# Reordering the third and fourth token tiles of the front phase on the Activation, Vector and Tensor queues, with the first steady tile written out by hand

A Trainium2 kernel in raw Bass, reviewed for correctness before it was run.

## The reference

~~~python
import numpy as np
import jax
import jax.numpy as jnp
def _softmax(x, axis=-1):
    return jax.nn.softmax(x, axis=axis)
def _gelu(x):
    return jax.nn.gelu(x, approximate=True)
def _silu(x):
    return jax.nn.silu(x)
def _sigmoid(x):
    return jax.nn.sigmoid(x)
def _layernorm(x, axis=-1, eps=1e-05):
    m = jnp.mean(x, axis=axis, keepdims=True)
    v = jnp.var(x, axis=axis, keepdims=True)
    return (x - m) / jnp.sqrt(v + eps)
def _scatter_add(tgt, idx, src, axis=0):
    return tgt.at[idx].add(src)
def _segment_sum(src, seg, n):
    return jax.ops.segment_sum(src, seg, n)
kernel_name = 'mk_recurrent_d1_jaxref_r2_9564ea'
def setup_inputs(seed: int=0):
    np.random.seed(seed)
    _w = jnp.asarray
    def _L0_attn_setup():
        import jax, jax.numpy as jnp
        import numpy as np
        D_MODEL = 1024
        N_HEADS = 16
        HEAD_DIM = D_MODEL // N_HEADS
        SCALE = HEAD_DIM ** (-0.5)
        key = jax.random.key(seed)
        ks = jax.random.split(key, 9)
        B, L, D = (4, 2048, D_MODEL)
        s = 1.0 / np.sqrt(D)
        inp = {'x': jax.random.normal(ks[0], (B, L, D), dtype=jnp.float32)}
        inp['Wq'] = jax.random.normal(ks[1], (D, D), dtype=jnp.float32) * s
        inp['bq'] = jnp.zeros((D,), dtype=jnp.float32)
        inp['Wk'] = jax.random.normal(ks[2], (D, D), dtype=jnp.float32) * s
        inp['bk'] = jnp.zeros((D,), dtype=jnp.float32)
        inp['Wv'] = jax.random.normal(ks[3], (D, D), dtype=jnp.float32) * s
        inp['bv'] = jnp.zeros((D,), dtype=jnp.float32)
        inp['Wo'] = jax.random.normal(ks[4], (D, D), dtype=jnp.float32) * s
        inp['bo'] = jnp.zeros((D,), dtype=jnp.float32)
        return inp
    _L0_attn_in = _L0_attn_setup()
    def _L0_ffn_setup():
        import jax, jax.numpy as jnp
        import numpy as np
        E = 8
        K = 2
        CAP = 256
        H = 1024
        F = 4096
        key = jax.random.key(seed)
        ks = jax.random.split(key, 6)
        inp = {'hidden_states': jax.random.normal(ks[0], (2, 512, H), jnp.float32), 'router_w': jax.random.normal(ks[1], (E, H), jnp.float32) * (0.01 / np.sqrt(H)), 'w1': jax.random.normal(ks[2], (F, H), jnp.float32) * (1.0 / np.sqrt(H)), 'b1': jax.random.normal(ks[3], (F,), jnp.float32) * 0.01, 'w2': jax.random.normal(ks[4], (H, F), jnp.float32) * (1.0 / np.sqrt(F)), 'b2': jax.random.normal(ks[5], (H,), jnp.float32) * 0.01}
        return inp
    _L0_ffn_in = _L0_ffn_setup()
    _d = {'L0_attn_x': _L0_attn_in['x'], 'L0_attn_Wq': _L0_attn_in['Wq'], 'L0_attn_bq': _L0_attn_in['bq'], 'L0_attn_Wk': _L0_attn_in['Wk'], 'L0_attn_bk': _L0_attn_in['bk'], 'L0_attn_Wv': _L0_attn_in['Wv'], 'L0_attn_bv': _L0_attn_in['bv'], 'L0_attn_Wo': _L0_attn_in['Wo'], 'L0_attn_bo': _L0_attn_in['bo'], 'L0_ffn_router_w': _L0_ffn_in['router_w'], 'L0_ffn_w1': _L0_ffn_in['w1'], 'L0_ffn_b1': _L0_ffn_in['b1'], 'L0_ffn_w2': _L0_ffn_in['w2'], 'L0_ffn_b2': _L0_ffn_in['b2']}
    _x0 = _d['L0_attn_x']
    _d['L0_attn_x'] = jax.random.normal(jax.random.fold_in(jax.random.key(seed), 1), (4, 1024, 1024), dtype=_x0.dtype)
    del _x0
    return _d
def reference(L0_attn_x, L0_attn_Wq, L0_attn_bq, L0_attn_Wk, L0_attn_bk, L0_attn_Wv, L0_attn_bv, L0_attn_Wo, L0_attn_bo, L0_ffn_router_w, L0_ffn_w1, L0_ffn_b1, L0_ffn_w2, L0_ffn_b2):
    def _L0_attn_ref(x, Wq, bq, Wk, bk, Wv, bv, Wo, bo):
        import jax, jax.numpy as jnp
        import numpy as np
        D_MODEL = 1024
        N_HEADS = 16
        HEAD_DIM = D_MODEL // N_HEADS
        SCALE = HEAD_DIM ** (-0.5)
        B, L, D = x.shape
        H, Hd = (N_HEADS, HEAD_DIM)
        q = jnp.einsum('bld,ed->ble', x, Wq) + bq
        k = jnp.einsum('bld,ed->ble', x, Wk) + bk
        v = jnp.einsum('bld,ed->ble', x, Wv) + bv
        phi_q = jax.nn.elu(q) + 1.0
        phi_k = jax.nn.elu(k) + 1.0
        phi_q = phi_q.reshape(B, L, H, Hd)
        phi_k = phi_k.reshape(B, L, H, Hd)
        v = v.reshape(B, L, H, Hd)
        kv_sum = jnp.cumsum(phi_k * v, axis=1)
        context = (phi_q * kv_sum).reshape(B, L, D) * SCALE
        return jnp.einsum('bld,ed->ble', context, Wo) + bo
    def _L0_ffn_ref(hidden_states, router_w, w1, b1, w2, b2):
        import jax, jax.numpy as jnp
        import numpy as np
        E = 8
        K = 2
        CAP = 256
        H = 1024
        F = 4096
        orig_shape = hidden_states.shape
        x = hidden_states.reshape(-1, H)
        N = x.shape[0]
        logits = x @ router_w.T
        probs = jax.nn.softmax(logits, axis=-1)
        top_p, top_i = jax.lax.top_k(probs, K)
        expert_flat = top_i.T.reshape(-1)
        probs_flat = top_p.T.reshape(-1)
        token_idx = jnp.tile(jnp.arange(N), K)
        onehot = (expert_flat[:, None] == jnp.arange(E)[None, :]).astype(jnp.int32)
        pos = jnp.take_along_axis(jnp.cumsum(onehot, axis=0), expert_flat[:, None], axis=1)[:, 0] - 1
        keep = pos < CAP
        dest = expert_flat * CAP + pos
        dest_m = jnp.where(keep, dest, E * CAP)
        buf = jnp.zeros((E * CAP, H), x.dtype).at[dest_m].set(x[token_idx], mode='drop')
        h = jax.nn.gelu(buf @ w1.T + b1, approximate=False) @ w2.T + b2
        gathered = jnp.where(keep[:, None], h[jnp.where(keep, dest, 0)], 0.0) * probs_flat[:, None]
        out = jnp.zeros_like(x).at[token_idx].add(gathered)
        return out.reshape(orig_shape)
    x = L0_attn_x
    xn = _layernorm(x, axis=-1)
    s = _L0_attn_ref(xn, L0_attn_Wq, L0_attn_bq, L0_attn_Wk, L0_attn_bk, L0_attn_Wv, L0_attn_bv, L0_attn_Wo, L0_attn_bo)
    g = _silu(_L0_ffn_ref(xn, L0_ffn_router_w, L0_ffn_w1, L0_ffn_b1, L0_ffn_w2, L0_ffn_b2))
    x = x + s * g
    return x
_drawn_inputs = setup_inputs
def setup_inputs(seed=0):
    import zlib
    import numpy as np
    out = dict(_drawn_inputs(seed))
    spreads = {'L0_attn_bq': (0.0, 0.432),
     'L0_attn_bk': (0.0, 0.333),
     'L0_attn_bv': (0.0, 0.1),
     'L0_attn_bo': (0.0, 2.0)}
    factors = {'L0_ffn_b1': 8.0, 'L0_ffn_b2': 8.0}
    for name, (base, spread) in spreads.items():
        noise = np.random.default_rng([zlib.crc32(name.encode()), seed]).standard_normal(out[name].shape)
        drawn = base * np.exp(spread * noise) if base else spread * noise
        out[name] = jnp.asarray(drawn.astype(out[name].dtype))
    for name, factor in factors.items():
        out[name] = (out[name] * factor).astype(out[name].dtype)
    return out
~~~

## The kernel before

This version passed the check below.

Parts that the change does not touch are left out, as marked.

~~~python
from contextlib import ExitStack
import numpy as np
import concourse.bass as bass
from concourse import mybir
F32 = mybir.dt.float32
F16 = mybir.dt.float16
I32 = mybir.dt.int32
U32 = mybir.dt.uint32
ALU = mybir.AluOpType
ACT = mybir.ActivationFunctionType
AX = mybir.AxisListType
ds = bass.ds
P = 128
TOKENS, D, F = 4096, 1024, 4096
SEQ = 1024
EXPERTS, TOPK, CAPACITY = 8, 2, 256
HEAD_DIM = 64
SCALE = HEAD_DIM ** -0.5
EPS = 1e-5
TILES = TOKENS // P
TOKEN_BLOCKS = TOKENS // 512
SEQ_TILES = SEQ // P
CH = D // P
SLOTS = EXPERTS * CAPACITY
SLOT_TILES = SLOTS // P
BLOCK = 512
BLOCKS = SLOTS // BLOCK
WIDE = SLOTS + P
GROUP = 32
NO_ROW = 8192
GF = 512
ATT_GROUPS, FFN_GROUPS = D // GF, F // GF
GROUPS = ATT_GROUPS + FFN_GROUPS
HALVES = 2
STEPS = HALVES * GROUPS
QUADS = 2 * STEPS
PAIRS = 4
HALF_TILES = SLOT_TILES // HALVES
XS, WS, KVS = 2.0 ** 5, 2.0 ** 8, 2.0 ** 4
WM, CS, HS = 2.0 ** 6, 1.0, 2.0 ** 2
HI, LO = 0, 1
PASSES = ((HI, HI), (HI, LO), (LO, HI))
UP = (1, 2, 6, 7, 5, 4, 3)
DOWN = (2, 1, 6, 5, 3, 7, 4)
A_OF = {1: "11", 2: "12", 3: "S4", 4: "22", 5: "S1", 6: "S2", 7: "S3"}
B_OF = {1: "11", 2: "21", 3: "22", 4: "T4", 5: "T1", 6: "T2", 7: "T3"}
A_NAMES = ("11", "12", "S2", "S1", "S4", "S3", "22")
UP_A = [A_OF[p] for p in UP]
DOWN_A = [A_OF[p] for p in DOWN]
C11, C12, C21, C22 = range(4)
DOWN_INTO = (C11, C11, C21, C22, C12, C22, C21)
DOWN_STARTS = (True, True, False, False, False, True, False)
# ... lines 53 to 65 left out
def build(nc, x, x_t, w_kv, router, w_up, w_down, b_k, b_v, b_q, b_o, b_1, b_2, out):
    kvs_dram = nc.dram_tensor("kvs_dram", (CH, P, WIDE), F32, kind="Internal").ap()
    s_dram = nc.dram_tensor("s_dram", (SLOT_TILES, P, D), F32, kind="Internal").ap()
    meta_dram = nc.dram_tensor("meta_dram", (SLOTS, 2), I32, kind="Internal").ap()
    xop_dram = nc.dram_tensor("xop_dram", (7, P, 2, 4, BLOCK), F16, kind="Internal").ap()
    xraw_dram = nc.dram_tensor("xraw_dram", (2, P, 2, 4, 2 * BLOCK), F16, kind="Internal").ap()
    up_dram = nc.dram_tensor("up_dram", (2 * GROUPS, 7, P, 2, BLOCK), F16, kind="Internal").ap()
    up_sums = nc.dram_tensor("up_sums", (2 * GROUPS, P, 4, BLOCK), F32, kind="Internal").ap()
    down_sums = nc.dram_tensor("down_sums", (GROUPS, P, 4, 2 * BLOCK), F32, kind="Internal").ap()
    down_dram = nc.dram_tensor("down_dram", (GROUPS, 7, P, 2, 2, BLOCK), F16, kind="Internal").ap()
    x_tiles = x.rearrange("(t p) d -> t p d", p=P)
    win_dram = kvs_dram.rearrange("c p s -> p c s")
    with ExitStack() as ctx:
        def sb(name, shape, dt):
            return ctx.enter_context(nc.sbuf_tensor(name, shape, dt))
        def sem(name):
            return ctx.enter_context(nc.semaphore(name))
# ... lines 83 to 98 left out
        US, DS = 4, 3
# ... lines 100 to 109 left out
        HOLE = BLOCK // 2
        KQ = 3
# ... lines 112 to 118 left out
        X_AT = {"11": (0, 0), "21": (4, 0), "22": (4, BLOCK), "T3": (0, 3 * BLOCK), "T1": (0, 2 * BLOCK),
                "T2": (4, 2 * BLOCK), "T4": (4, 3 * BLOCK)}
        X_NAMES = list(X_AT)
# ... lines 122 to 128 left out
        UP_AT = {"11": 0, "12": 1, "22": 2, "S1": 0, "S4": 1, "S2": 2, "S3": 3}
        DOWN_AT = {"11": 0, "22": 2, "21": 3, "T2": 0, "T3": 1, "T1": 2, "T4": 3}
        LATE_UNITS = 12
        late_sums = xnT_rows[:, 8:12, HOLE:2 * HOLE]
        UNITS = [("up", k, c) for k in range(3) for c in range(2)]
# ... lines 134 to 141 left out
        G_STAGE = {"11": 0, "12": 1, "S4": 1, "22": 2, "21": 3, "S3": 3, "S2": 4, "S1": 5}
# ... lines 143 to 152 left out
        WL = 7
# ... lines 154 to 218 left out
        bank = [ctx.enter_context(nc.psum_tensor(f"pair{i}", [P, 2 * BLOCK], F32)) for i in range(4)]
# ... lines 220 to 247 left out
        kexp_ready, phik_ready = sem("kexp_ready"), sem("phik_ready")
        kv_ready, kvhi_ready, kvlo_ready = sem("kv_ready"), sem("kvhi_ready"), sem("kvlo_ready")
        win_ready, win_stored = sem("win_ready"), sem("win_stored")
        tail_stored = sem("tail_stored")
# ... lines 252 to 271 left out
        INV_XW = 1.0 / (XS * WS)
        INV_XM = 1.0 / (XS * WM)
        ORDER = tuple(range(GROUPS)) + (1, 2, 3, 4, 5, 0) + tuple(range(6, GROUPS))
        AGAIN = GROUPS + 5
# ... lines 276 to 285 left out
        DOWN_A_ORDER = tuple(DOWN_A)
# ... lines 287 to 319 left out
        X_ORDER = (0, 1, 2, 3, 6, 7, 8, 9, 10, 4, 5, 11, 14, 15, 12, 13) + tuple(range(16, 32))
        VALUES = ("11", "22", "12", "21")
        LAST = STEPS - 1
        def last_at(j, t):
            return 14 * LAST + 14 * (t // 2) + 2 * LAST_ADDS[t // 2].index(j) + t % 2
        LAST_ADDS = ((1, 2, 3, 0, 4, 5, 6), (1, 0, 2, 3, 4, 5, 6))
        LAST_TILES = (0, 1, 4, 5, 2, 3, 6, 7)
# ... lines 327 to 331 left out
        DOWN_IN_CHAIN = (False, True, True, True, True, False, False)
# ... lines 333 to 341 left out
        TRANSPOSED, KEPT = ((bank[0], bank[1]), (bank[0], bank[0]), (bank[0], bank[0])), (bank[2], bank[3])
        def turned(t, h):
            return 2 * t + h + 1
        def kept_in(t, h):
            return 6 + 2 * t + h + 1
        def split_ready(eng, q):
            eng.wait_ge(wkv_ready, q + 1)
        def all_chunks(pair):
            return pair[:, :].rearrange("p (c t) -> p c t", c=CH)
        def kept_bank(u, h):
            return bank[2 + u] if h else bank[3 - u]
        @block.sync
        def _(sp):
# ... lines 355 to 364 left out
            def load_x(t):
                if t >= 2:
                    sp.wait_ge(kxlo_ready, t - 1)
                sp.dma_start(x_in[t % 2], x_tiles[t]).then_inc(kx_loaded[t % 2], 16)
            load_x(0)
# ... lines 370 to 402 left out
            for h in (HI, LO):
                sp.dma_start(xT[1][:, h, :, :], x_hl_fourth[:, h, :], transpose=True).then_inc(rows_turned[1], 16)
            sp.wait_ge(tables_ready, 2)
            pairs = sp.value_load(loops_i[0:1, 0:1], min_val=3, max_val=TILES // 2)
# ... lines 407 to 417 left out
            def load_next(t, u):
                sp.wait_ge(kxlo_ready, t + 1)
                apart(sp)
                sp.dma_start(x_in[u], x_tiles[(t + 2) % TILES]).then_inc(kx_loaded[u], 16)
# ... lines 422 to 427 left out
            def turn_after(t, u):
                sp.wait_ge(kxlo_ready, t + 2)
                apart(sp)
                sp.wait_ge(proj_done, 4 * t)
                apart(sp)
                sp.dma_start(xT[1 - u][:, :, :, :].rearrange("p h c t -> p (h c) t"),
                             x_hl[1 - u][:, :, :].rearrange("p h d -> p (h d)"), transpose=True)\
                  .then_inc(rows_turned[1 - u], 16)
            store_sums(1, 1)
            store_sums(2, 0)
# ... lines 438 to 440 left out
            with sp.Fori(2, pairs) as g:
                for u in range(2):
                    turn_after(2 * g + u, u)
                    store_sums(2 * g + u, u)
                    load_next(2 * g + u + 1, 1 - u)
            sp.wait_ge(rows_turned[0], 16 * pairs + 16)
            apart(sp)
            sp.wait_ge(rows_turned[1], 16 * pairs)
            apart(sp)
            def load_up_op(a):
# ... lines 451 to 495 left out
            for a in range(US):
                load_up_op(a)
            sp.wait_ge(front_read, kept_in(2 * pairs, LO))
            for c, at, n in ((0, 0, BLOCK), (4, 0, 2 * BLOCK)):
                for h in (HI, LO):
# ... lines 501 to 503 left out
            at = sp.value_load(start_i[0:1, ds(last, 1)], min_val=0, max_val=SLOTS)
            sp.wait_ge(sums_read, 2 * pairs)
            sp.wait_ge(win_stored, 16 * last + 32)
            apart(sp)
# ... lines 508 to 598 left out
        def _(pool):
# ... lines 600 to 666 left out
            load_unit(0)
            pool.wait_ge(front_done, kept_in(2, LO))
            load_unit(1)
            for u in range(in_time):
# ... lines 671 to 677 left out
            def save_s(n, sums):
                half = n // GROUPS
                for c, added in sums:
                    pool.wait_ge(down_added, 14 * n + added)
                    tile = HALF_TILES * half + PAIRS * (c // 2)
                    e = slice((c % 2) * BLOCK, (c % 2 + 1) * BLOCK)
                    pool.dma_start(s_dram[tile:tile + PAIRS, :, e].rearrange("t p e -> p t e"), acc[:, :, c, :])\
                      .then_inc(s_stored, 16)
            FIRST_SUMS, LAST_SUMS = ((C11, 4), (C12, 10)), ((C22, 12), (C21, 14))
# ... lines 687 to 738 left out
        def _(act):
# ... lines 740 to 742 left out
            def high_wkv(*qs):
                for q in qs:
                    act.wait_ge(wkv_loaded[q % WL], 16 * (q // WL + 1))
                    nc.scalar.activation(wkv[:, q, HI, :], kv_stage[q % WL], ACT.Copy, scale=WS).then_inc(wkv_hi, 1)
            def high_x(u, n, to):
                act.wait_ge(kx_ready, n)
                nc.scalar.activation(to[:, HI, :], x_in[u], ACT.Copy, scale=XS).then_inc(kxhi_ready, 1)
# ... lines 750 to 754 left out
            def copy_turned(t, h):
                act.wait_ge(front_done, turned(t, h))
                copy(xT[t % 2][:, h, :, :], all_chunks(TRANSPOSED[t][h])).then_inc(front_read, 1)
            def copy_kept(t, h, at, src=None):
                act.wait_ge(front_done, kept_in(t, h))
                apart(act)
                copy(xnT[:, h, :, at], all_chunks(src or KEPT[h])).then_inc(front_read, 1)
            def exp_k(t, half):
                act.wait_ge(proj_read, 4 + 4 * t + half + 1)
                act.wait_ge(kv_ready, 2 * t + half + 1)
                e = slice(half * BLOCK, (half + 1) * BLOCK)
# ... lines 766 to 771 left out
            high_wkv(0, 1)
            high_x(0, 1, x_hl[0])
            high_wkv(2)
            copy_scores(0)
            copy_turned(0, HI)
            copy_turned(0, LO)
            high_wkv(3, 4, 5, 6, 7)
            high_x(1, 2, x_hl[1])
            copy_scores(1)
            high_wkv(8)
            copy_turned(1, HI)
            high_wkv(9)
            copy_turned(1, LO)
            exp_k(0, 0)
            exp_k(0, 1)
            high_wkv(10, 11)
            copy_scores(2)
            high_wkv(12, 13, 14)
            copy_scores(3)
            high_wkv(15)
            split_ready(act, 12)
            high_x(0, 3, x_hl_third)
            copy_scores(4)
            copy_scores(5)
            high_kv(0, 0, kv_first)
            high_kv(0, 1, kv_first)
            copy_scores(6)
            exp_k(1, 0)
            copy_scores(7)
            exp_k(1, 1)
            copy_turned(2, HI)
            split_ready(act, 15)
            high_x(1, 4, x_hl_fourth)
            copy_turned(2, LO)
            high_kv(1, 0, kv_hl)
            high_kv(1, 1, kv_hl)
            act.wait_ge(tables_ready, 1)
            copy_kept(0, HI, slice(0, P))
            copy_kept(0, LO, slice(0, P))
            act.wait_ge(tables_ready, 2)
            at = act.value_load(start_i[0:1, 2:3], min_val=0, max_val=SLOTS)
            copy_kept(1, HI, ds(at, P))
            copy_kept(1, LO, ds(at, P))
            exp_k(2, 0)
            at = act.value_load(start_i[0:1, 3:4], min_val=0, max_val=SLOTS)
            copy_kept(2, HI, ds(at, P))
            copy_kept(2, LO, ds(at, P))
            exp_k(2, 1)
            at = act.value_load(start_i[0:1, 4:5], min_val=0, max_val=SLOTS)
            copy_kept(3, HI, ds(at, P), kept_bank(0, HI))
            copy_kept(3, LO, ds(at, P), kept_bank(0, LO))
            act.wait_ge(kv_summed, 2)
            high_kv(2, 0, kv_hl)
            high_kv(2, 1, kv_hl)
            high_x(0, 5, x_hl[0])
            act.wait_ge(rows_turned[1], 32)
            act.wait_ge(tables_ready, 3)
            kept = act.value_load(start_i[0:1, TILES + 1:TILES + 2], min_val=0, max_val=SLOTS)
            tails = act.value_load(loops_i[0:1, 1:2], min_val=1, max_val=SLOT_TILES + 1)
            with act.Fori(0, tails) as n:
                at = nc.s_assert_within(kept + n * P, 0, SLOTS)
                for h in (HI, LO):
                    copy(xnT[:, h, :, ds(at, P)], zero_c[:, :].unsqueeze(2).to_broadcast((P, CH, P)))
            copy(act_scratch[:, :], zero_c[:, :]).then_inc(x_filled, 1)
            act.wait_ge(x_filled, 1)
            def tile(t, u):
                exp_k(t, 0)
                at = act.value_load(start_i[0:1, ds(t + 2, 1)], min_val=0, max_val=SLOTS)
                copy_kept(t + 1, HI, ds(at, P), kept_bank(u, HI))
                exp_k(t, 1)
                copy_kept(t + 1, LO, ds(at, P), kept_bank(u, LO))
                high_x(u, t + 3, x_hl[u])
                high_kv(t, 0, kv_hl)
                high_kv(t, 1, kv_hl)
            tile(3, 1)
            pairs = act.value_load(loops_i[0:1, 0:1], min_val=3, max_val=TILES // 2)
            with act.Fori(2, pairs) as g:
                for u in range(2):
                    tile(2 * g + u, u)
            act.wait_ge(biases_loaded, 32)
            def high_x_sum(i):
                half, s, c, b = 1 - i // 16, i % 16 // 8, i % 8 // 2, i % 2
                act.wait_ge(xsum_done, X_ORDER.index(i) + 1)
                nc.scalar.activation(x_sum(half, s, b)[:, HI, c, :], out_bank(2 * c + b), ACT.Copy).then_inc(xsum_hi, 1)
            def high_up(k, j):
                a = split_up(k, j)
                act.wait_ge(up_loaded[a % US], 16 * (a // US + 1))
                if k:
                    act.wait_ge(up_done, 7 * (k - 1) + j + 1)
                    if 2 < k < 2 * GROUPS:
                        act.wait_ge(up_saved[j], 16 * (k - 2))
                nc.scalar.activation(up_ring(j)[:, HI, :], up_at(a), ACT.Copy, scale=WM).then_inc(up_hi, 1)
            def high_down(n, j):
                d = 7 * n + j
# ... lines 866 to 888 left out
            KVQS = [(k, i) for k in range(QUADS) if is_attention(k // 2) for i in range(4)]
            KVQ_HALF = len(KVQS) // HALVES
# ... lines 891 to 1072 left out
        def _(dve):
            nc.vector.memset(nothing, 0.0).then_inc(zeros_ready, 1)
            scratch = [small[:, 0, n:n + 1] for n in range(TILES)]
            for i, (s, n) in enumerate(((logits_read, 2), (proj_read, 4), (win_stored, 48), (tail_stored, 16),
                         (kv_ready, 2), (kvlo_ready, 2), (rows_turned[0], 32))):
                nc.vector.memset(scratch[i], 0.0).then_inc(s, n)
            dve.wait_ge(router_loaded, 16)
# ... lines 1080 to 1087 left out
            def stats_x(u, n, loaded):
# ... lines 1089 to 1104 left out
                for i in range(3):
# ... lines 1106 to 1111 left out
                    nc.vector.scalar_tensor_tensor(rstd[u][:, :] if last else y, a, 1.5, y, ALU.add, ALU.mult)\
                      .then_inc(rstd_ready if last else root_step, 1)
            def norm_x(u, col, n):
                dve.wait_ge(rstd_ready, n)
                nc.vector.tensor_copy(rstd_t[:, ds(col, 1)], rstd[u][:, :])
                nc.vector.tensor_scalar(x_in[u], x_in[u], mv[u][:, 0:1], rstd[u][:, :],
                                        ALU.subtract, ALU.mult).then_inc(kx_ready, 1)
            def low_x(u, n, to):
                dve.wait_ge(kxhi_ready, n)
                nc.vector.scalar_tensor_tensor(to[:, LO, :], x_in[u], XS, to[:, HI, :],
                                               ALU.mult, ALU.subtract).then_inc(kxlo_ready, 1)
            def low_wkv(*qs):
                for q in qs:
# ... lines 1125 to 1150 left out
            def read_k(t, half):
                dve.wait_ge(proj_done, 4 * t + half + 1)
                e = half_row(half)
                nc.vector.scalar_tensor_tensor(k_raw[:, e], out_bank(half), INV_XW, bk_row[:, e],
                                               ALU.mult, ALU.add).then_inc(proj_read, 1)
            def phi_k(t, half):
                dve.wait_ge(kexp_ready, 2 * t + half + 1)
                e = half_row(half)
                nc.vector.scalar_tensor_tensor(k_exp[:, e], k_exp[:, e], 1.0,
                                               k_raw[:, e], ALU.min, ALU.add).then_inc(phik_ready, 1)
            def read_v(t, half):
                e = half_row(half)
                dve.wait_ge(proj_done, 4 * t + 2 + half + 1)
                nc.vector.scalar_tensor_tensor(v_raw[:, e], out_bank(2 + half), INV_XW, bv_row[:, e],
                                               ALU.mult, ALU.add).then_inc(proj_read, 1)
            def times_k(t, half):
                e = half_row(half)
                dve.wait_ge(proj_read, 4 + 4 * t + 2 + half + 1)
                dve.wait_ge(phik_ready, 2 * t + half + 1)
                nc.vector.tensor_tensor(v_raw[:, e], v_raw[:, e], k_exp[:, e], ALU.mult).then_inc(kv_ready, 1)
            def low_kv(t, half, to):
                e = half_row(half)
                dve.wait_ge(kvhi_ready, 2 * t + half + 1)
                nc.vector.scalar_tensor_tensor(to[:, LO, e], v_raw[:, e], KVS, to[:, HI, e],
                                               ALU.mult, ALU.subtract).then_inc(kvlo_ready, 1)
            stats_x(0, 1, 16)
            low_wkv(0)
            norm_x(0, 0, 1)
            low_wkv(1)
            low_x(0, 1, x_hl[0])
            dve.wait_ge(sums_w_done, 1)
            own.link(nc.vector.tensor_scalar(rw_sum[:, :], out_bank(7)[:, 0:EXPERTS], -1.0 / D, None, ALU.mult))
# ... lines 1183 to 1186 left out
            low_wkv(6)
            norm_x(1, 1, 2)
            low_wkv(7)
            low_x(1, 2, x_hl[1])
            dve.wait_ge(k_row_loaded, 16)
            read_k(0, 0)
# ... lines 1193 to 1201 left out
            choose(3)
            norm_x(0, 2, 3)
            low_wkv(15)
            low_x(0, 3, x_hl_third)
            choose(4)
            dve.wait_ge(v_row_loaded, 16)
            read_v(0, 0)
            read_v(0, 1)
            times_k(0, 0)
            times_k(0, 1)
# ... lines 1212 to 1220 left out
            phi_k(1, 1)
            norm_x(1, 3, 4)
            low_x(1, 4, x_hl_fourth)
            def flat4(a):
                return a[:, :, :, :].rearrange("p k e t -> p (k e t)")
# ... lines 1226 to 1241 left out
            nc.vector.tensor_copy(kept_h[:, :], kept).then_inc(kept_ready, 1)
            read_v(1, 0)
            read_v(1, 1)
            times_k(1, 0)
            dve.wait_ge(ranks_ready, 1)
# ... lines 1247 to 1251 left out
            own.link(nc.vector.tensor_scalar(rank_kept[:, 0:TILES], rank_kept[:, 0:TILES], -1.0, None, ALU.add))
            def kept_columns(u, col):
                return nc.vector.tensor_scalar(select[u][:, :], iota[:, :], rank_kept[:, ds(col, 1)], None,
                                               ALU.is_equal)
            for u in range(2):
                kept_columns(u, u).then_inc(select_ready, 1)
            times_k(1, 1)
            last_tile, count = small[:, 5, :], small[:, 6, :]
# ... lines 1260 to 1290 left out
            def sums(u, t, last=False):
# ... lines 1292 to 1295 left out
                for c in range(2):
                    ins = nc.vector.scalar_tensor_tensor(
                        w[:, 4 * c:4 * c + 4, :],
                        bank[2 + u][:, c * BLOCK:(c + 1) * BLOCK].rearrange("p (c s) -> p c s", c=4), 1.0 / KVS,
                        carry[:, 4 * c:4 * c + 4].unsqueeze(2).to_broadcast((P, 4, P)), ALU.mult, ALU.add)
                ins.then_inc(sums_read, 1)
                if not last:
                    dve.wait_ge(sums_read, t)
                    nc.vector.tensor_scalar(carry[:, :], w[:, :, P - 1], go_on[:, ds(t, 1)], None, ALU.mult)\
                      .then_inc(win_ready, 1)
            def tile(t, u, g):
                read_k(t, 0)
                sums(u, t)
                stats_x(u, t + 3, 16 * g + 32)
                read_k(t, 1)
                norm_x(u, t + 2, t + 3)
                kept_columns(u, t + 2)
                places(u, t)
                phi_k(t, 0)
                phi_k(t, 1)
                low_x(u, t + 3, x_hl[u])
                for half in range(2):
                    read_v(t, half)
                    times_k(t, half)
                for half in range(2):
                    low_kv(t, half, kv_hl)
            dve.wait_ge(front_done, kept_in(0, LO))
            kept_columns(0, 2).then_inc(select_ready, 1)
            read_k(2, 0)
            for t in range(2):
                ins = places(t, t)
            ins.then_inc(tables_ready, 1)
            low_kv(1, 0, kv_hl)
            low_kv(1, 1, kv_hl)
            phi_k(2, 0)
            stats_x(0, 5, 48)
            dve.wait_ge(front_done, kept_in(1, LO))
            kept_columns(1, 3)
            sums(1, 1)
            read_k(2, 1)
            sums(0, 2)
            read_v(2, 0)
            phi_k(2, 1)
            read_v(2, 1)
            times_k(2, 0)
            times_k(2, 1)
            norm_x(0, 4, 5)
            places(0, 2)
            low_kv(2, 0, kv_hl)
            low_kv(2, 1, kv_hl)
            kept_columns(0, 4)
            low_x(0, 5, x_hl[0])
            tile(3, 1, 1)
            pairs = dve.value_load(loops_i[0:1, 0:1], min_val=3, max_val=TILES // 2)
            with dve.Fori(2, pairs) as g:
                for u in range(2):
                    tile(2 * g + u, u, g)
            def low_x_sum(i):
                half, s, c, b = 1 - i // 16, i % 16 // 8, i % 8 // 2, i % 2
                dve.wait_ge(xsum_hi, X_ORDER.index(i) + 1)
                to = x_sum(half, s, b)
                nc.vector.scalar_tensor_tensor(to[:, LO, c, :], out_bank(2 * c + b), 1.0, to[:, HI, c, :],
                                               ALU.mult, ALU.subtract).then_inc(xsum_lo, 1)
            last = 2 * pairs
            for i in X_ORDER[:4]:
                low_x_sum(i)
            sums(0, last, last=True)
            def low_up(k, j):
                a = split_up(k, j)
                dve.wait_ge(up_hi, a + 1)
                nc.vector.scalar_tensor_tensor(up_ring(j)[:, LO, :], up_at(a), WM, up_ring(j)[:, HI, :],
                                               ALU.mult, ALU.subtract).then_inc(up_w[j], 16)
            def low_down(n, j):
                d = 7 * n + j
                dve.wait_ge(down_hi, d + 1)
                nc.vector.scalar_tensor_tensor(down_ring[:, j, :, LO, :], down_stage[d % DS].rearrange("p (c n) -> p c n", c=2),
                                               WM, down_ring[:, j, :, HI, :], ALU.mult, ALU.subtract).then_inc(down_w[j], 16)
            def scale_weights():
                nc.vector.tensor_tensor(prob[:, :, :], prob[:, :, :],
                                        rstd_t[:, 0:TILES].unsqueeze(1).to_broadcast((P, TOPK, TILES)), ALU.mult)
                nc.vector.tensor_tensor(logits[:, :, :], logits[:, :, :],
                                        rstd_t[:, 0:TILES].unsqueeze(2).to_broadcast((P, TILES, EXPERTS)), ALU.mult)\
                  .then_inc(scaled, 1)
            def gate_weights():
                own = Chain(dve, dve_weights)
                dve.wait_ge(probs_ready, 1)
                own.link(nc.vector.tensor_reduce(z[:, :], logits[:, :, :], AX.X, ALU.add))
                own.link(nc.vector.reciprocal(z[:, :], z[:, :]))
                own.link(nc.vector.tensor_tensor(prob[:, :, :], prob[:, :, :], keep[:, :, :], ALU.mult))
                own.link(nc.vector.tensor_tensor(prob[:, 0, :], prob[:, 0, :], prob[:, 1, :], ALU.add))
                nc.vector.tensor_tensor(meta[:, :, 1].bitcast(F32), prob[:, 0, :], z[:, :], ALU.mult).then_inc(meta_ready, 1)
# ... lines 1387 to 1656 left out
        def _(pe):
# ... lines 1658 to 1677 left out
            def turn(t, h, src):
# ... lines 1679 to 1681 left out
                ins.then_inc(front_done, 1)
            def keep_x(t, h, src, u, to=None):
                for c in range(CH):
                    ins = mm((to or KEPT[h])[:, c * P:(c + 1) * P], src[:, h, c * P:(c + 1) * P], select[u][:, :],
                             start=True, stop=True)
                ins.then_inc(front_done, 1)
            def project_chunks(u, n, chunks, first=0, last=CH - 1):
                e = slice((n % 2) * BLOCK, (n % 2 + 1) * BLOCK)
                for c in chunks:
# ... lines 1691 to 1695 left out
            def arriving(v, *chunks, first=0):
                for c in chunks:
                    split_ready(pe, CH * v + c)
                    for n in (2 * v, 2 * v + 1):
                        project_chunks(0, n, (c,), first=first)
            pe.wait_ge(zeros_ready, 1)
            zeros = nothing.bitcast(F16)
# ... lines 1703 to 1711 left out
            pe.wait_ge(kxhi_ready, 1)
            turn(0, HI, x_hl[0])
            pe.wait_ge(kxlo_ready, 1)
            turn(0, LO, x_hl[0])
            pe.wait_ge(zeros_ready, 4)
            scores_by_token(0)
            pe.wait_ge(front_read, turned(0, LO))
            arriving(0, 0, 1)
            half_scores(1, 0)
# ... lines 1721 to 1723 left out
            scores_by_token(1)
            pe.wait_ge(proj_read, 4 + 2)
            pe.wait_ge(kxhi_ready, 2)
            turn(1, HI, x_hl[1])
            half_scores(2, 0)
            pe.wait_ge(front_read, turned(1, HI))
            pe.wait_ge(kxlo_ready, 2)
            turn(1, LO, x_hl[1])
            arriving(1, 0)
            pe.wait_ge(front_read, turned(1, LO))
            project_chunks(1, 0, range(0, 3))
            half_scores(2, 1)
            project_chunks(1, 0, range(3, 5))
            scores_by_token(2)
            arriving(1, 1)
            half_scores(3, 0)
            project_chunks(1, 0, range(5, 7))
            arriving(1, 2, 3, 4)
            project_chunks(1, 1, range(0, 1))
            half_scores(3, 1)
            arriving(1, 5)
            scores_by_token(3)
            half_scores(4, 0)
            arriving(1, 6)
            project_chunks(1, 1, range(1, 4))
            half_scores(4, 1)
            project_chunks(1, 1, range(4, 6))
            scores_by_token(4)
            half_scores(5, 0)
            arriving(1, 7)
            half_scores(5, 1)
            project_chunks(1, 1, range(6, 7))
            scores_by_token(5)
            half_scores(6, 0)
            project_chunks(1, 0, range(7, CH))
            project_chunks(1, 1, range(7, CH))
            half_scores(6, 1)
            pe.wait_ge(proj_read, 4 + 3)
            project_chunks(1, 2, range(0, 1))
            scores_by_token(6)
            half_scores(7, 0)
            project_chunks(1, 2, range(1, 3))
            half_scores(7, 1)
            project_chunks(1, 2, range(3, 5))
            scores_by_token(7)
            pe.wait_ge(proj_read, 4 + 6)
            pe.wait_ge(kxhi_ready, 3)
            turn(2, HI, x_hl_third)
            project_chunks(1, 2, range(5, CH))
            pe.wait_ge(front_read, turned(2, HI))
            pe.wait_ge(kxlo_ready, 3)
            turn(2, LO, x_hl_third)
            project_chunks(1, 3, range(0, 6))
            pe.wait_ge(chosen_ready, TOKEN_BLOCKS)
            picks = chosen[:, :, :, :].rearrange("p k e t -> p (k e t)")
            mm(out_bank(4), before[:, :], picks, start=True, stop=True)
            mm(out_bank(5), ones[:, :], picks, start=True, stop=True).then_inc(places_ready, 1)
            project_chunks(1, 3, range(6, CH))
            pe.wait_ge(front_read, turned(2, LO))
            project_chunks(0, 0, range(CH))
            project_chunks(0, 1, range(0, 2))
            pe.wait_ge(kept_ready, 1)
            pe.wait_ge(logits_read, TOKEN_BLOCKS + 2)
            mm(out_bank(6)[:, 0:TILES], before[:, :], kept_h[:, :], start=True, stop=True)
            mm(out_bank(7)[:, 0:TILES], ones[:, :], kept_h[:, :], start=True, stop=True).then_inc(ranks_ready, 1)
            project_chunks(0, 1, range(2, 7))
            def project(u, t, n):
                pe.wait_ge(proj_read, 4 * t + n + 1)
                project_chunks(u, n, range(CH))
            def sum_kv(u, par, src=kv_hl):
                for c in range(CH):
                    for h in (HI, LO):
                        ins = mm(bank[2 + u][:, c * P:(c + 1) * P], src[:, h, c * P:(c + 1) * P], upto[par][:, :],
                                 start=(h == HI), stop=(h == LO))
                ins.then_inc(kv_summed, 1)
            def tile(t, u, turns):
                pe.wait_ge(rows_turned[u], turns)
                project(u, t, 0)
                pe.wait_ge(kvlo_ready, 2 * t + 2)
                pe.wait_ge(front_read, kept_in(t, HI))
                sum_kv(u, 1 - u)
                pe.wait_ge(kxlo_ready, t + 2)
                pe.wait_ge(front_read, kept_in(t, LO))
                keep_x(t + 1, HI, x_hl[1 - u], 1 - u, kept_bank(u, HI))
                project(u, t, 1)
                pe.wait_ge(sums_read, t)
                keep_x(t + 1, LO, x_hl[1 - u], 1 - u, kept_bank(u, LO))
                project(u, t, 2)
                project(u, t, 3)
            pe.wait_ge(select_ready, 1)
            keep_x(0, HI, x_hl[0], 0)
            keep_x(0, LO, x_hl[0], 0)
            project_chunks(0, 1, range(7, CH))
            pe.wait_ge(proj_read, 4 + 7)
            project_chunks(0, 2, range(0, 1))
            pe.wait_ge(select_ready, 2)
            pe.wait_ge(front_read, kept_in(0, HI))
            keep_x(1, HI, x_hl[1], 1)
            project_chunks(0, 2, range(1, 2))
            pe.wait_ge(front_read, kept_in(0, LO))
            keep_x(1, LO, x_hl[1], 1)
            project_chunks(0, 2, range(2, 3))
            pe.wait_ge(select_ready, 3)
            pe.wait_ge(front_read, kept_in(1, HI))
            keep_x(2, HI, x_hl_third, 0)
            project_chunks(0, 2, range(3, 4))
            pe.wait_ge(front_read, kept_in(1, LO))
            keep_x(2, LO, x_hl_third, 0)
            project_chunks(0, 2, range(4, CH))
            pe.wait_ge(front_read, kept_in(2, LO))
            pe.wait_ge(tables_ready, 4)
            pe.wait_ge(kvlo_ready, 4)
            sum_kv(1, 0, src=kv_first)
            pe.wait_ge(proj_read, 4 + 8)
            project_chunks(0, 3, range(0, 1))
            pe.wait_ge(kvlo_ready, 6)
            sum_kv(0, 1)
            project_chunks(0, 3, range(1, CH))
            pe.wait_ge(kxlo_ready, 4)
            pe.wait_ge(sums_read, 1)
            keep_x(3, HI, x_hl_fourth, 1, kept_bank(0, HI))
            pe.wait_ge(sums_read, 2)
            keep_x(3, LO, x_hl_fourth, 1, kept_bank(0, LO))
            tile(3, 1, 32)
            pairs = pe.value_load(loops_i[0:1, 0:1], min_val=3, max_val=TILES // 2)
            with pe.Fori(2, pairs) as g:
                for u in range(2):
                    tile(2 * g + u, u, 16 * g + 16)
            def x_sum_product(i):
                half, s, c, b = 1 - i // 16, i % 16 // 8, i % 8 // 2, i % 2
                if i >= 8:
                    pe.wait_ge(xsum_lo, X_ORDER.index(i - 8) + 1)
                terms = (((("12", 1), ("11", 0)), (("22", 1), ("12", 0))),
                         ((("21", 1), ("22", 0)), (("11", 1),)))[s][b]
                for m, (name, plus) in enumerate(terms):
                    cc, at = (0 if name[0] == "1" else 4) + c, 2 * BLOCK * half + (BLOCK if name[1] == "2" else 0)
                    for h in (HI, LO):
                        ins = mm(out_bank(2 * c + b), (ident if plus else nident)[:, :], xnT[:, h, cc, at:at + BLOCK],
                                 start=(s == 0 and m == 0 and h == HI),
                                 stop=(m == len(terms) - 1 and h == LO), skip_group_check=True)
                ins.then_inc(xsum_done, 1)
            pe.wait_ge(front_read, kept_in(2 * pairs, LO))
            for i in range(4):
                pe.wait_ge(proj_read, 8 * pairs + (2, 2, 3, 4)[i])
                x_sum_product(i)
            for i in X_ORDER[4:6]:
                x_sum_product(i)
            pe.wait_ge(kvlo_ready, 4 * pairs + 2)
            sum_kv(0, 1)
            for i in X_ORDER[6:]:
                if i == 4:
                    pe.wait_ge(sums_read, 2 * pairs)
                x_sum_product(i)
            def product(k, j, out_to, first):
                pe.wait_ge(up_w[j], 16 * (k + 1))
                if k == 2 * GROUPS:
                    pe.wait_ge(x_loaded[j], 32)
                if k == 0:
                    pe.wait_ge(xsum_lo, (25, 26, 32, 32, 32, 32, 32)[j])
                x_in_op, w = x_op(B_OF[UP[j]]), up_ring(j)
                i = 0
                for c in range(4):
                    for a, b in PASSES:
# ... lines 1887 to 1975 left out
def kernel(L0_attn_x, L0_attn_Wq, L0_attn_bq, L0_attn_Wk, L0_attn_bk, L0_attn_Wv, L0_attn_bv, L0_attn_Wo,
# ... lines 1977 to 2003 left out
    args = [nc.dram_tensor(n, a.shape, F32, kind="ExternalInput").ap() for n, a in arrays.items()]
    out = nc.dram_tensor("out", (TOKENS, D), F32, kind="ExternalOutput").ap()
# ... lines 2006 to 2009 left out
~~~

## The change

The change lets the Tensor engine start tile 3's projections while it would otherwise wait for the Vector engine to release the prefix-sum banks. The call `tile(3, 1, 32)` is unrolled so that its chunks fill the gaps around `keep_x(3, ...)`. Normalisation and the high/low split of tile 4 move earlier on the Vector and Activation engines, so that `kxlo_ready` reaches 5 before the Tensor engine needs it. The arithmetic is meant to stay the same.

~~~diff
--- before.py
+++ after.py
@@ -819,12 +819,12 @@
             exp_k(2, 1)
             at = act.value_load(start_i[0:1, 4:5], min_val=0, max_val=SLOTS)
             copy_kept(3, HI, ds(at, P), kept_bank(0, HI))
             copy_kept(3, LO, ds(at, P), kept_bank(0, LO))
+            high_x(0, 5, x_hl[0])
             act.wait_ge(kv_summed, 2)
             high_kv(2, 0, kv_hl)
             high_kv(2, 1, kv_hl)
-            high_x(0, 5, x_hl[0])
             act.wait_ge(rows_turned[1], 32)
             act.wait_ge(tables_ready, 3)
             kept = act.value_load(start_i[0:1, TILES + 1:TILES + 2], min_val=0, max_val=SLOTS)
             tails = act.value_load(loops_i[0:1, 1:2], min_val=1, max_val=SLOT_TILES + 1)
@@ -1334,18 +1334,18 @@
             sums(1, 1)
             read_k(2, 1)
             sums(0, 2)
             read_v(2, 0)
+            norm_x(0, 4, 5)
+            read_v(2, 1)
+            kept_columns(0, 4)
+            low_x(0, 5, x_hl[0])
             phi_k(2, 1)
-            read_v(2, 1)
             times_k(2, 0)
             times_k(2, 1)
-            norm_x(0, 4, 5)
             places(0, 2)
             low_kv(2, 0, kv_hl)
             low_kv(2, 1, kv_hl)
-            kept_columns(0, 4)
-            low_x(0, 5, x_hl[0])
             tile(3, 1, 1)
             pairs = dve.value_load(loops_i[0:1, 0:1], min_val=3, max_val=TILES // 2)
             with dve.Fori(2, pairs) as g:
                 for u in range(2):
@@ -1838,14 +1838,29 @@
             project_chunks(0, 3, range(0, 1))
             pe.wait_ge(kvlo_ready, 6)
             sum_kv(0, 1)
             project_chunks(0, 3, range(1, CH))
+            pe.wait_ge(rows_turned[1], 32)
+            pe.wait_ge(proj_read, 4 * 3 + 1)
+            project_chunks(1, 0, range(0, 4))
             pe.wait_ge(kxlo_ready, 4)
             pe.wait_ge(sums_read, 1)
             keep_x(3, HI, x_hl_fourth, 1, kept_bank(0, HI))
+            project_chunks(1, 0, range(4, 6))
             pe.wait_ge(sums_read, 2)
             keep_x(3, LO, x_hl_fourth, 1, kept_bank(0, LO))
-            tile(3, 1, 32)
+            project_chunks(1, 0, range(6, CH))
+            project(1, 3, 1)
+            pe.wait_ge(kvlo_ready, 8)
+            pe.wait_ge(front_read, kept_in(3, HI))
+            sum_kv(1, 0)
+            pe.wait_ge(kxlo_ready, 5)
+            pe.wait_ge(front_read, kept_in(3, LO))
+            keep_x(4, HI, x_hl[0], 0, kept_bank(1, HI))
+            project(1, 3, 2)
+            pe.wait_ge(sums_read, 3)
+            keep_x(4, LO, x_hl[0], 0, kept_bank(1, LO))
+            project(1, 3, 3)
             pairs = pe.value_load(loops_i[0:1, 0:1], min_val=3, max_val=TILES // 2)
             with pe.Fori(2, pairs) as g:
                 for u in range(2):
                     tile(2 * g + u, u, 16 * g + 16)
~~~

## The check

The check is the build for the chip, then a run in the instruction-level simulator with its race detector on. The run must end, and the outputs must be finite and agree with the reference within bounds. The ways it can end:

A. it passes
B. a data race: two accesses to the same memory (SBUF, PSUM or DRAM) that nothing orders, a PSUM bank conflict among them
C. a semaphore race: a wait that different increments can meet, or an increment or clear that is not ordered with a wait and can change what the wait sees
D. deadlock or hang: instructions wait on each other for ever, whether the build finds the cycle, the simulator stops, or the run times out
E. NaN or inf turns up in an output or on the way
F. wrong values: finite, but they differ from the reference by more than the check allows
G. a read of memory that was never written or still holds another tile's data, or an access out of bounds
H. the build refuses the kernel: no space, an operand or instruction that the hardware rules do not allow, or a check of the builder such as low-precision accumulation
I. the chip stops the program with an error

## The review, before the run

**Deadlock (riskiest: three queues reordered together).**
- Vector now blocks in `low_x(0, 5, x_hl[0])` on `kxhi_ready` 5, before `phi_k(2, 1)`, `times_k(2, ...)` and `low_kv(2, ...)`.
- That count comes from Activation's `high_x(0, 5, ...)`, which now precedes `act.wait_ge(kv_summed, 2)` and `high_kv(2, ...)`. Had it stayed after `high_kv(2, ...)`, which should need the `times_k(2, ...)` product, the two queues would block each other. Both sides moved.
- `high_x` follows `copy_kept(3, LO)`, which needs `keep_x(3, LO)` on Tensor. That needs `rows_turned[1]` 32, `proj_read` 13, `kxlo_ready` 4 and `sums_read` 2.
- `read_k(2, 0)` gives `proj_read` 13 (seed 4, plus 8 for two tiles, plus 1). `sums(0, 2)` gives `sums_read` 2. Both stand before `low_x` on Vector.
- `exp_k(2, 1)` needs `proj_read` 14 and `kv_ready` 6, and both are met earlier.
- The `rows_turned[1]` transposes are issued before `sp.wait_ge(tables_ready, 2)`, well upstream. Some waits ahead of them are not shown, but the only shown reuse conditions are tile 3's split and tile 1's projections.

**Tile 3 on Tensor.**
- `project(1, 3, 1)` needs `proj_read` 14, and n = 2 and 3 need 15 and 16. The order of reads `read_k(2,0)`, `read_k(2,1)`, `read_v(2,0)`, `read_v(2,1)` is unchanged, so each count still names the right bank.
- `sum_kv(1, 0)` needs `kvlo_ready` 8 (seed 2 plus six). `low_kv(2, ...)` follows `low_x` and closes no cycle.
- Vector's `tile(3, 1, 1)` needs `proj_done` 13, then `kv_summed` 3, then 14. Tensor produces 13 and 14 before the sum, which is harmless.

**PSUM banks.** The Trainium skill's PSUM page treats any two engines on one bank and quadrant as a collision, so each reuse needs an order.
- `keep_x(3, HI)` writes `bank[3]` after `sums_read` 1. `keep_x(3, LO)` writes `bank[2]` after `sums_read` 2.
- `sum_kv(1, 0)` writes `bank[3]` after `front_read` 13. `keep_x(4, HI)` writes `bank[2]` after `front_read` 14. `keep_x(4, LO)` writes `bank[3]` after `sums_read` 3.
- The split accumulation of `project_chunks(1, 0, ...)` covers chunks 0–3, 4–5 and 6–7 once each in `out_bank(0)`. The intervening `keep_x` starts touch only `bank[2]` and `bank[3]`, so no start clears its bits.

**SBUF reuse.**
- `select[0]`: `kept_columns(0, 4)` used to be shielded by `phi_k(2, 1)`. It now stands after `sums(0, 2)` and `read_v(2, 0)`. The latter waits for `proj_done` 11, which Tensor posts after `keep_x(2, LO)`. `keep_x(4)` reads it after `kxlo_ready` 5, posted later on Vector.
- `select[1]`: `kept_columns(1, 5)` follows `proj_done` 13, whose last chunk is still issued after `keep_x(3, LO)`.
- `x_hl[0]`: its old reader `keep_x(0, ...)` finished before `copy_kept(0, ...)` on Activation and before Vector's `front_done` wait. The next transpose waits for `kxlo_ready` 5.
- `x_in[0]`: `norm_x` waits for `rstd_ready` 5. The low split waits for `kxhi_ready` 5, so the same-engine write and read pass through semaphores. The reload waits for `kxlo_ready`.
- `upto[0]`: `places(0, 2)` still precedes `low_kv(2, ...)`, and Tensor waits for `kvlo_ready` 8.
- `kv_hl`: `high_kv(2, ...)` still waits for `kv_summed` 2.
- `xT[1]`: overwritten only after `proj_done` 16, still the last projection of tile 3. `xT[0]` waits for `proj_done` 12.

**Semaphores.** Each touched engine counter keeps its order of increments. `rows_turned[1]` 32 needs both DMAs in full, and 48 cannot arrive before tile 3 is projected.

**Numerics and layout.** Operands, banks and parities match the old `tile(3, 1, 32)`: `sum_kv(1, 0)`, `x_hl[0]`, select 0, `kept_bank(1, ...)`. No accumulation order within a sum changes.

**Least trusted place:** Vector waiting in `low_x(0, 5)` ahead of `phi_k(2, 1)`, together with the unseen waits before tile 3's transposes.

Chances: A 91%, B 3%, C 1%, D 3%, E 0.5%, F 0.5%, G 0.5%, H 0.4%, I 0.1%.

Forecast: A

## The result

The version passed the check. It also gave the right result on a Trainium2 chip.

## An earlier try

An earlier version of this change failed with a data race:

~~~text
RaceCondition: Single-core race (core 0)
READ(spare) without proper synchronization with prior op WRITE(spare) which is DVE instruction #304, but this READ is only synchronized with DVE instructions through #303.
Prior Instruction I-6914 : DVE TensorScalarPtr out=[dt.float16@spare_set+256:[[1024, 128], [1, 128]]] in=[dt.float32@spare_set:[[512, 128], [1, 128]], dt.float32@rank_kept_set+4:[[34, 128], [1, 1]]] op0=AluOpType.is_equal reverse0=False op1=AluOpType.bypass reverse1=False apply_transpose=False is_tensor_scalar_addr=False is_scalar_tensor_tensor=False is_tensor_tensor_scan=False negate_second_output=False 
Current Instruction I-11013 :  PE Matmult wait:S[front_read]>=14 out=[dt.float32@pair2_set:[[1024, 128], [1, 128]]] in=[dt.float16@spare_set+256:[[1024, 128], [1, 128]], dt.float16@arena_set+36864:[[67584, 128], [1, 128]]] start_tensor_calc=True stop_tensor_calc=True tile_size=(128, 128) tile_position=(0, 0) 
~~~

From that version to this one:

~~~diff
--- before.py
+++ after.py
@@ -1331,26 +1331,26 @@
             stats_x(0, 5, 48)
             dve.wait_ge(front_done, kept_in(1, LO))
             kept_columns(1, 3)
             sums(1, 1)
             read_k(2, 1)
             sums(0, 2)
             read_v(2, 0)
             norm_x(0, 4, 5)
             read_v(2, 1)
+            kept_columns(0, 4)
             low_x(0, 5, x_hl[0])
             phi_k(2, 1)
             times_k(2, 0)
             times_k(2, 1)
             places(0, 2)
             low_kv(2, 0, kv_hl)
             low_kv(2, 1, kv_hl)
-            kept_columns(0, 4)
             tile(3, 1, 1)
             pairs = dve.value_load(loops_i[0:1, 0:1], min_val=3, max_val=TILES // 2)
             with dve.Fori(2, pairs) as g:
                 for u in range(2):
                     tile(2 * g + u, u, g)
             def low_x_sum(i):
                 half, s, c, b = 1 - i // 16, i % 16 // 8, i % 8 // 2, i % 2
                 dve.wait_ge(xsum_hi, X_ORDER.index(i) + 1)
                 to = x_sum(half, s, b)
~~~

## Which parts matter

Each of these was run through the same check:

- the change without its part at lines 823 to 823 (from `act.wait_ge(kv_summed, 2)`) of the kernel before: deadlocked ("DeadlockException: Deadlock detected! / simulate(): machine quiescent with 9 timeline(s) still parked — deadlock: /   core 0 I-10992: parked on SemWait { wait: SyncWait { sync_type: semaphore, id: 168, ant_name: Some("kvlo_ready"), wait_mode: sem_ge_imm, wait_value: Some(8), wait_reg: None }, receive_overhead_ns: 12 }")
- the change without its part at lines 1842 to 1842 (from `pe.wait_ge(kxlo_ready, 4)`) of the kernel before: failed with a data race ("RaceCondition: Single-core race (core 0) / READ(arena) without proper synchronization with prior op WRITE(arena) that updates rows_turned1 to 16, but this READ only waited on rows_turned1 >= 0. The prior op is SDMA packets on HWDGE queue of SP (qSPDynamicHW) engines 0,1,2,3,4,5,6,7,8,9,10,11,12,13,14,15 (#42 on engine 0). / Prior Instruction I-120 :  SP DmaTransposeAnt wait:S[proj_done]>=8 out=[dt.float16@arena_set+43008:[[67584, 128], [128, 8], [1, 128]]] in=[dt.float16@xnT_set+28800:[[34816, 128], [1, 1024]]] tile_src_rows=16 tile_src_cols=128  update:")
- the change without its part at lines 1845 to 1847 (from `pe.wait_ge(sums_read, 2)`) of the kernel before: passed the check

## Why

**The selection matrix for tile 4.** `kept_columns(0, 4)` writes `select[0]` and posts no semaphore. `keep_x(4, HI, x_hl[0], 0, kept_bank(1, HI))` reads it on the Tensor engine. Later Vector instructions order the two: `low_x(0, 5, x_hl[0])` follows `kept_columns(0, 4)` and raises `kxlo_ready` to 5, for which the Tensor engine runs `pe.wait_ge(kxlo_ready, 5)`. In this version `low_kv(2, 1, kv_hl)` follows the write too, and the Tensor engine waits for its count with `pe.wait_ge(kvlo_ready, 8)`.

The earlier try decides this. There `kept_columns(0, 4)` stood behind `low_kv(2, 1, kv_hl)`, while `low_x` had already moved up. The Tensor engine had waited for `kvlo_ready` 8 and `kxlo_ready` 5, and neither covered the write. The tool names an `is_equal` with scalar column `rank_kept_set+4` as DVE instruction #304, and a matmul into `pair2_set` covered only through #303. By position, #303 is probably `low_kv(2, 1, kv_hl)`. Moving one line ahead of `low_x` cured it.

In the other direction, `kept_columns(0, 4)` must not overwrite `select[0]` under `keep_x(2, ...)`. `read_v(2, 0)` waits for `proj_done` 11. The Tensor engine finishes that projection in `project_chunks(0, 2, range(4, CH))`, which it issues after `keep_x(2, LO, x_hl_third, 0)`.

**Progress across three queues.**
- On Vector, `low_x(0, 5, x_hl[0])` stands before `times_k(2, ...)` and `low_kv(2, ...)`. It waits for `kxhi_ready` 5.
- On Activation, `high_x(0, 5, x_hl[0])` posts that. It stands after `copy_kept(3, LO, ...)` and before `act.wait_ge(kv_summed, 2)` and `high_kv(2, ...)`.
- On Tensor, `keep_x(3, LO, ...)`, which the copy needs, stands before `pe.wait_ge(kvlo_ready, 8)`.

So the chain runs forward from `keep_x(3, LO)` to the copy, `high_x`, `low_x`, `low_kv(2, 1)` and then `sum_kv(1, 0)`.

The run without the part at line 823 deadlocked with a timeline parked on `kvlo_ready` 8. That count is 2 from the seed plus two for each of tiles 0 to 2, and Vector posts the last one behind `low_x`. The label does not settle whether that run restored the old `high_x` line. If it did not, the fifth increment of `kxhi_ready` would be that of the `high_x` in Activation's `tile(3, 1)`, behind `exp_k(3, 0)`, which waits for `kv_ready` 7 from `times_k(2, 0)`. If it did, Activation reaches `high_kv(2, ...)`, whose product `times_k(2, ...)` stands behind `low_x`. Both readings stop Vector at the same line.

**The transposed rows of tile 3.** `project_chunks(1, 0, range(0, 4))` reads `xT[1]` before the old `tile(3, 1, 32)` would have waited. `pe.wait_ge(rows_turned[1], 32)` now stands in front of it, and 32 is both transposes in full. Without the block at line 1842, the detector reported a read of `arena` that had waited only for `rows_turned1 >= 0`. The printed transpose waits for `proj_done` 8, so it cannot overwrite tile 1's rows early.

**The accumulation split by `keep_x(3, ...)`.** Chunks 0–3, 4–5 and 6–7 go to `out_bank(0)`, while both `keep_x(3, ...)` calls write `bank[3]` and `bank[2]`. The run with the old `tile(3, 1, 32)` back passed. It repeats chunks 0–3 as part of a full `project(u, t, 0)`. So the hand-written tile is not needed for right values, and the early chunks alone do no harm.

**`select[1]`.** `kept_columns(1, 5)` on Vector follows the wait for `proj_done` 13. The final chunks, `project_chunks(1, 0, range(6, CH))`, come after `keep_x(3, LO, ...)`. `read_k(3, 1)`, which also stands before `kept_columns(1, 5)`, waits for `proj_done` 14, and that projection too is issued after the call.

**Not settled.** No run removes the `sums_read` or `front_read` waits that guard `bank[2]` and `bank[3]`. The body of `high_kv` is left out, and those of `sums` and `project_chunks` are partly left out.

## On a chip

The version also gave the right result on a Trainium2 chip; the number of runs is not shown. Per the Trainium skill's "PSUM — Partial Sum Buffer", the chip neither stalls nor arbitrates two engines on one bank and quadrant, so safety at other timings rests on the semaphore waits in the code, among them those on `proj_read`, `sums_read` and `front_read`.

## The review in hindsight

The forecast was right. The deciding step was "`keep_x(4)` reads it after `kxlo_ready` 5, posted later on Vector": it checked that the write with no increment precedes the increment the reader waits for, which is exactly where the earlier try failed. The sentence "Both sides moved" found the other hinge, and the deadlock in the run without the part at line 823 is consistent with it.

The statement "`kept_columns(0, 4)` used to be shielded by `phi_k(2, 1)`" holds through Activation. `phi_k(2, 1)` waits for `kexp_ready` 6, which `exp_k(2, 1)` should post, and that stands behind `copy_kept(2, LO, ...)`, which waits for `keep_x(2, LO)`. It was not the sole cover: in the old order the write already stood behind `sums(0, 2)` and both `read_v(2, ...)` calls, and it still does.

The unseen waits before tile 3's transposes, one half of what it trusted least, are partly answered by the printed wait on `proj_done` 8.

## What to carry to other kernels

When an instruction that raises a semaphore moves earlier, list every write before it that has no increment of its own. Any reader that relied on that count loses its cover for a write left behind.
When work that reads a buffer moves ahead of the helper that held the wait, the wait has to move with it, unless an earlier wait already covers the read.
When one queue gains an earlier blocking wait, place the instruction that posts the count in its own queue and check that nothing in front of it needs what now stands behind the wait.
